# A change to a kernel

A Trainium2 kernel in raw Bass for eight cores. Each change is traced through the code before it is run; then its result is given, and at the end why.

## The inputs

From the reference program:

~~~python
kernel_name = 'mk_metaformer_d1_conv_nchw384_898b98'
~~~

The reference program's inputs, by name, type and shape, before any split over the cores:

~~~text
x: float32 [4, 384, 64, 64]
L0_conv_ln_w: float32 [96]
L0_conv_ln_b: float32 [96]
L0_conv_w_qkv: float32 [128, 96]
L0_conv_bn1_g: float32 [128]
L0_conv_bn1_b: float32 [128]
L0_conv_bn1_m: float32 [128]
L0_conv_bn1_v: float32 [128]
L0_conv_w_proj: float32 [384, 384]
L0_conv_bn2_g: float32 [384]
L0_conv_bn2_b: float32 [384]
L0_conv_bn2_m: float32 [384]
L0_conv_bn2_v: float32 [384]
L0_ffn_c_fc_1: float32 [1536, 32]
L0_ffn_c_fc_2: float32 [1, 12]
L0_ffn_c_proj_1: float32 [32, 1536]
L0_ffn_c_proj_2: float32 [12, 1]
~~~

## The kernel

This version passes the check below. Parts that the changes do not touch are left out, as marked.

~~~python
from contextlib import ExitStack
from itertools import chain
import numpy as np
import concourse.bass as bass
from concourse import mybir
F32, F16, BF16 = mybir.dt.float32, mybir.dt.float16, mybir.dt.bfloat16
ALU = mybir.AluOpType
ACT = mybir.ActivationFunctionType
AX = mybir.AxisListType
ds = bass.ds
B, C, H, W = 4, 384, 64, 64
N = H * W
CORES = 8
SHARES = CORES // B
OWN = N // SHARES
P = 128
PD, QK = 96, 16
QKV = 2 * QK + PD
KT = C // P
CH = 512
NCH = N // CH
NG = OWN // CH
TPC = CH // P
SKIP = C - PD
NT = N // P
DFF, DR, DB = 1536, 32, 12
JT = DFF // P
NSTK = 6 * QK
NROW = NSTK + 3
VP = 2 * PD + 2
VN = 2 * PD + 1
KPU = 2
NU = NT // KPU
UW = KPU * CH
RING = 4
LN_IN_EPS, LN_ATTN_EPS, LN_FFN_EPS, BN_EPS = 1e-6, 1e-5, 1e-5, 1e-5
F16_TOP = 2.0 ** 14
SKIP_SCALE = 2.0 ** 9
U_SCALE = 2.0 ** 9
W_TOP = 2.0 ** 12
TINY = 1e-30
SCALE = QK ** -0.5
EXP_SHIFT = 10 / SCALE
POOL_LOW = tuple(i for i in range(NU) if i not in (2, 7, 12))
DVE_HIGH = (2, 7)
DVE_LOW = tuple(i for i in range(NU) if i not in POOL_LOW)
ACT_HIGH = tuple(i for i in range(NU) if i not in DVE_HIGH)
NMX = TPC * NCH
LEAD = 3
SKIP_AT = (1, 3, 4, 7)
assert len(SKIP_AT) == NG
MAX_AT = [2, 0, 3, 3, 2, 2, 0, 3, 3, 3, 1, 0, 3, 3, 2, 2]
MAX_ROWS_AT = 11
FINISH_AT = (3, 5, 8, 13, 14)
LAST_FINISH_AT = (3, 5, 8, 10, 11)
assert len(FINISH_AT) == TPC + 1
MAX_EARLY = sum(MAX_AT[MAX_ROWS_AT:])
assert sum(MAX_AT) == NMX
N_QKV_LOADS, N_LOADS = 4, 14
TERMS = 3 * KT
PRODUCTS_AHEAD = (6, 6, 6, 0)
PRODUCTS_AT = [5] * 6 + [2] * 2 + [5, 5, 4, 3] + [2] * 6 + [3] * 6 + [3] * 3
assert sum(PRODUCTS_AHEAD) + sum(PRODUCTS_AT) == (NG - 1) * TPC * TERMS
DOWN_AFTER, Z_COPY_AFTER, Z_TURN_AFTER, LAST_TURN_AT = 6, 15, 19, (8, 10, 11)
EARLY_TURNS = {0: (0, 0, 5), 1: (0, 1, 4), 2: (0, 2, 5), 3: (1, 0, 4), 4: (1, 1, 5), 5: (1, 2, 4)}
EARLY_PRODUCTS, PRODUCTS_FROM = 6, 6
EARLY_OUT = (8, 9, 11, 12)
NORMALISE_AT, SPLIT_AT = 13, 15
WP_SCALED_AT, WP_HIGH_AT, WP_LOW_AT = (0, 4), (0, 8), (2, 13)
FC_HIGH_AT, FC_LOW_AT, FOLD_AT, SHIFT_AT = (1, 6), (2, 15), (3, 2), (3, 5)
MXC = NMX + 2
UP_BANKS = (0, 1, 2)
Z_BANK = 3
TILE_BANKS = (4, 5, 7)
TURN_BANK = 6
Z_AT = CH // 2
RESULTS_POOL = ((0, 1, 2, 3), (0, 1, 2, 3), (), (3,))
RESULTS_DVE = ((), (), (0, 1, 2, 3), (0, 1, 2))
LAST_STORES = (0, 3, 1, 2)
FIRST_MAX_BANKS = (4, 5, 6)
ROW_BANK, SET_UP_BANK = 3, 7
def first_max_bank(c, t):
    return FIRST_MAX_BANKS[(c * TPC + t) % len(FIRST_MAX_BANKS)]
def tile_bank(q, t):
    return TILE_BANKS[t % 2] if q == 0 else TILE_BANKS[((q - 1) * TPC + t) % len(TILE_BANKS)]
def u_bank(q):
    return Z_BANK if q == 0 else TURN_BANK
def max_tiles_at(i):
    first = sum(MAX_AT[MAX_ROWS_AT:i]) if i >= MAX_ROWS_AT else MAX_EARLY + sum(MAX_AT[:i])
    return range(first, first + MAX_AT[i])
def build(nc, A):
    ctx = ExitStack()
    with ctx:
        def sb(name, shape, dt=F32):
            return ctx.enter_context(nc.sbuf_tensor(name, shape, dt))
        def sem(name):
            return ctx.enter_context(nc.semaphore(name))
# ... lines 98 to 107 left out
        wp_raw = sb("wp_raw", [P, KT, C])
        fc_raw = sb("fc_raw", [P, DFF])
        fc1 = sb("fc1", [3 * DR, DFF], F16)
        p1t = sb("p1t", [P, JT, DR])
        p2_row = sb("p2_row", [P, C])
        sum_parts = sb("sum_parts", [P, DR])
        fold = sb("fold", [P, C])
        gelu_scale = sb("gelu_scale", [P, 1])
        binv_row = sb("binv_row", [P, C])
        shift_row = sb("shift_row", [P, C])
        tops = sb("tops", [P, 4])
        top = sb("top", [P, 8])
        col_scale = sb("col_scale", [P, KT])
        ks = sb("ks", [P, N], BF16)
        qs = sb("qs", [P, OWN], BF16)
        vs = sb("vs", [P, NT, VP], F16)
        xm_hi = sb("xm_hi", [P, NG * TPC, C], F16)
        xm_lo = sb("xm_lo", [P, NG * TPC, C], F16)
        xtok = sb("xtok", [P, NCH, TPC, C])
        wide = sb("wide", [P, N])
        xch = wide[0:PD, :]
        cent = wide[:, 0:TPC * C].rearrange("p (t c) -> p t c", t=TPC)
        xc = [half_kb.bitcast(F16).rearrange("p (k a n) -> p k a n", k=KT, a=2)
              for half_kb in (wide[:, TPC * C:2 * TPC * C], fc_raw[:, :])]
        zs = wide[:, 3072:3584]
        pool32 = sb("pool32", [P, 8192])
        p32 = pool32[:, 0:RING * UW].rearrange("p (r n) -> p r n", r=RING)
# ... lines 135 to 165 left out
        ztok = sb("ztok", [P, 2, TPC, DR])
# ... lines 167 to 180 left out
        ps = ctx.enter_context(nc.psum_tensor("ps", [P, 8, 512], F32))
        def bank16(b, dt):
            return ps[:, b, :].bitcast(dt)
# ... lines 184 to 189 left out
        tau_ready = sem("tau_ready")
        tops_ready = sem("tops_ready")
        row_copied = sem("row_copied")
        wp_scaled = sem("wp_scaled")
        wp_high = sem("wp_high")
        fc_high = sem("fc_high")
        shift_step = sem("shift_step")
        mean_scaled = sem("mean_scaled")
        wp_ready = sem("wp_ready")
        residual_ready = sem("residual_ready")
        set_up = sem("set_up")
        w_qkv_ready = sem("w_qkv_ready")
        qkv_loaded = sem("qkv_loaded")
        fc_ready = sem("fc_ready")
        x_arrived = [sem(f"x_arrived{j}") for j in range(NCH)]
        a_stat = sem("a_stat")
        a_eps = sem("a_eps")
        a_var = sem("a_var")
        a_rstd = sem("a_rstd")
# ... lines 209 to 217 left out
        skip_f = sem("skip_f")
# ... lines 219 to 238 left out
        x1_ready = sem("x1_ready")
# ... lines 240 to 242 left out
        centred = sem("centred")
        folded = sem("folded")
        c_rstd = sem("c_rstd")
        u_split = sem("u_split")
        ut_ready = sem("ut_ready")
        ut_copied = sem("ut_copied")
        h_ready = sem("h_ready")
        g_ready = sem("g_ready")
        z_ready = sem("z_ready")
        z_copied = sem("z_copied")
        down_done = sem("down_done")
        zt_ready = sem("zt_ready")
        zt_copied = sem("zt_copied")
        spread_dve = sem("spread_dve")
        spread_pool = sem("spread_pool")
        out_dve = sem("out_dve")
        out_pool = sem("out_pool")
        stored = sem("stored")
        xtok_v = A["xtok"].rearrange("(t p) c -> p t c", p=P)
        out_v = A["out"].rearrange("(t p) c -> p t c", p=P)
        block = ctx.enter_context(nc.Block())
        @block.sync
        def _(sp):
            sp.dma_start(raw_qkv[:, :], A["w_qkv"]).then_inc(qkv_loaded, 16)
            sp.dma_start(ln[:, :], A["ln"].partition_broadcast(P)).then_inc(qkv_loaded, 16)
            for j in range(NCH):
                if j == 1:
                    sp.wait_ge(qkv_loaded, 16 * N_QKV_LOADS)
                if j == 3:
                    sp.wait_ge(w_loaded, 16 * N_LOADS)
                sp.dma_start(xch[:, ds(j * CH, CH)], A["x"][:, ds(j * CH, CH)]).then_inc(x_arrived[j], 16)
                sp.dma_start(xtok[:, j, :, :], xtok_v[:, j * TPC:(j + 1) * TPC, :]).then_inc(x_arrived[j], 16)
            for q in range(NG - 1):
                if RESULTS_POOL[q]:
                    sp.wait_ge(out_pool, sum(len(r) for r in RESULTS_POOL[:q + 1]))
                if RESULTS_DVE[q]:
                    sp.wait_ge(out_dve, sum(len(r) for r in RESULTS_DVE[:q + 1]))
                sp.dma_start(out_v[:, q * TPC:(q + 1) * TPC, :], xtok[:, q, :, :]).then_inc(stored, 16)
            dve_before, pool_before = (sum(len(r) for r in of[:NG - 1]) for of in (RESULTS_DVE, RESULTS_POOL))
            for t in LAST_STORES:
                if t in RESULTS_POOL[-1]:
                    sp.wait_ge(out_pool, pool_before + RESULTS_POOL[-1].index(t) + 1)
                else:
                    sp.wait_ge(out_dve, dve_before + RESULTS_DVE[-1].index(t) + 1)
                sp.dma_start(out_v[:, (NG - 1) * TPC + t, :], xtok[:, NG - 1, t, :]).then_inc(stored, 16)
            sp.wait_ge(stored, 16 * (NG - 1 + TPC))
        @block.tensor
        def _(pe):
            mm = pe.matmul
            def set_up_qkv():
                pe.wait_ge(w1_ready, 1)
                pe.transpose(ps[0:PD, SET_UP_BANK, 0:P], w1, ident[:, :])
                mm(ps[:, ROW_BANK, 0:P], ones[:, :], diag[:, :], start=True, stop=True).then_inc(set_pe, 1)
            def set_up_scales():
                pe.wait_ge(tau_ready, 1)
                for k in range(KT):
                    mm(ps[:, ROW_BANK, k * P:(k + 1) * P], ones[:, :], diag_bn[:, k, :], start=True, stop=True)
                mm(ps[0:PD, SET_UP_BANK, 0:1], ident[:, 2 * QK:], sc[:, 3:4], start=True, stop=True)
                pe.transpose(ps[0:4, SET_UP_BANK, 8:8 + P], tops[:, :], ident[:, :]).then_inc(set_pe, 1)
            def set_up_tops():
                pe.wait_ge(tops_ready, 1)
                mm(ps[:, SET_UP_BANK, 256:260], ones[0:4, :], diag_top, start=True, stop=True).then_inc(set_pe, 1)
            def qkv_products(j):
                pe.wait_ge(x_arrived[j], 32)
                if j >= 2:
                    pe.wait_ge(qkv_scaled, j - 1)
                for t in range(TPC):
                    last = mm(ps[:, j % 2, t * QKV:(t + 1) * QKV], xch[:, j * CH + t * P:j * CH + (t + 1) * P], w_qkv[:, :],
                              start=True, stop=True)
                last.then_inc(qkv_ready, 1)
# ... lines 313 to 325 left out
            def max_tile(gq, g, idx):
                t, c = divmod(idx, NCH)
                pe.wait_ge(mx_free, gq * MXC + idx + 1)
                mm(ps[:, 4 + idx % 2, :], qs[0:NSTK, ds(g * CH + t * P, P)], ks[0:NSTK, c * CH:(c + 1) * CH],
                   start=True, stop=True).then_inc(mx_ready, 1)
            def first_max_chunk(c):
                pe.wait_ge(stk_copied, c + 1)
                for t in range(TPC):
                    n = c * TPC + t
                    pe.wait_ge(mx_free, n + 3 - len(FIRST_MAX_BANKS))
                    mm(ps[:, first_max_bank(c, t), :], qs[0:NSTK, t * P:(t + 1) * P], ks[0:NSTK, ds(c * CH, CH)],
                       start=True, stop=True).then_inc(mx_ready, 1)
            def max_rows(gq):
                pe.wait_ge(mx_free, gq * MXC + NMX + 1)
                pe.wait_ge(nm_step, (gq + 1) * 6)
                for t in range(TPC):
                    last = pe.transpose(bank16(4, BF16)[0:3, t * P:(t + 1) * P], nms[:, t, :], ident_b[:, :])
                last.then_inc(mx_ready, 1)
# ... lines 344 to 353 left out
            def values(gq, i, between=None):
                if i in POOL_LOW:
                    pe.wait_ge(low_pool, (gq + 1) * len(POOL_LOW) + (POOL_LOW.index(i) + 1))
                else:
                    pe.wait_ge(low_dve, (gq + 1) * len(DVE_LOW) + (DVE_LOW.index(i) + 1))
                if i == 0 and gq >= 1:
                    pe.wait_ge(acs_ready, gq * 2)
# ... lines 361 to 378 left out
                    def next_max():
                        if tiles and i < MAX_ROWS_AT and left >= 1:
                            max_tile(gq + 1, g + 1, tiles.pop(0))
                        if tiles and i > MAX_ROWS_AT and left >= 2:
                            max_tile(gq + 2, g + 2, tiles.pop(0))
# ... lines 384 to 414 left out
            def project(q):
                terms = [(part, k, w) for k in range(KT) for part, w in ((0, wp_hi), (0, wp_lo), (1, wp_hi))]
                for t in range(TPC):
                    bk = ps[:, tile_bank(q, t), 0:C]
                    for n, (part, k, w) in enumerate(terms):
                        if n == 0:
# ... lines 421 to 427 left out
                            elif q == 0 or q == 1 and t < 2:
                                pe.wait_ge(x1_ready, q * TPC + t - 1)
                            else:
                                pe.wait_ge(x1_ready, q * TPC + t + 1 - len(TILE_BANKS))
                        last = mm(bk, xc[q % 2][:, k, part, t * P:(t + 1) * P], w[:, k, :], start=(n == 0), stop=(n == TERMS - 1))
                        if n == TERMS - 1:
                            last.then_inc(y_ready, 1)
                        yield
            def turn_u(q):
                pe.wait_ge(u_split, (q + 1) * 4)
                if q >= 1:
                    pe.wait_ge(xt_copied, NG * KT)
                for t in range(TPC):
                    last = pe.transpose(bank16(u_bank(q), F16)[0:3 * DR, t * P:(t + 1) * P], us[:, q % 2, t, :], ident_h[:, :])
                last.then_inc(ut_ready, 1)
            def up(q, j):
                n = q * JT + j
                if j == 0:
                    pe.wait_ge(ut_copied, q + 1)
                    pe.wait_ge(wp_ready, 2)
                if n < len(UP_BANKS):
                    pe.wait_ge(xt_copied, 2 * KT + n + 1)
                pe.wait_ge(g_ready, n + 1)
                mm(ps[:, UP_BANKS[n % len(UP_BANKS)], :], fc1[:, j * P:(j + 1) * P], uc[:, q % 2, :], start=True, stop=True
                   ).then_inc(h_ready, 1)
            def down(q, r):
                pe.wait_ge(g_ready, q * JT + 4 * r + 4 + len(UP_BANKS))
                if r == 0 and q >= 1:
                    pe.wait_ge(z_copied, q)
                for c in range(4):
                    last = mm(ps[c * DR:(c + 1) * DR, Z_BANK, :], p1t[:, 4 * r + c, :], gel[:, 4 * r + c, :],
                              start=(r == 0), stop=(r == JT // 4 - 1), tile_position=(0, c * DR))
                last.then_inc(down_done, 1)
            def turn_z(q):
                pe.wait_ge(z_copied, q + 1)
                if q >= 1:
                    pe.wait_ge(zt_copied, q)
                for t in range(TPC):
                    last = mm(ps[:, TURN_BANK, Z_AT + t * DR:Z_AT + (t + 1) * DR], zs[:, t * P:(t + 1) * P], sum_parts[:, :],
                              start=True, stop=True)
                last.then_inc(zt_ready, 1)
            def phase_c():
                products = chain(*(project(q) for q in range(1, NG)))
                for n in range(NG * JT + Z_TURN_AFTER - JT + 1):
                    q, j = divmod(n, JT)
                    if j == 0 and q < NG:
                        turn_u(q)
                        for _ in range(PRODUCTS_AHEAD[q]):
                            next(products)
                    if q < NG:
                        up(q, j)
                    if n in LAST_TURN_AT:
                        turn_input(NG - 1, LAST_TURN_AT.index(n), TURN_BANK)
                    if n < len(PRODUCTS_AT):
                        for _ in range(PRODUCTS_AT[n]):
                            next(products)
                    done, step = divmod(n - DOWN_AFTER, 4)
                    if step == 0 and 0 <= done < NG * JT // 4:
                        down(*divmod(done, JT // 4))
                    if n >= Z_TURN_AFTER and (n - Z_TURN_AFTER) % JT == 0:
                        turn_z((n - Z_TURN_AFTER) // JT)
            def phase_b():
                pe.wait_ge(v_lo, NCH)
                max_rows(0)
                for i in range(LEAD):
                    scores(0, 0, i)
                    for idx in range(MAX_EARLY * i // LEAD, MAX_EARLY * (i + 1) // LEAD):
                        max_tile(1, 1, idx)
                for g in range(NG):
                    group(g, g, min(2, NG - 1 - g))
# ... lines 498 to 513 left out
        def _(act):
# ... lines 515 to 548 left out
            def skip_values(j):
# ... lines 550 to 553 left out
                for t in range(TPC):
                    last = act.activation(skip[:, s, t, :], xtok[:, j, t, PD:C], ACT.Relu,
                                          bias=skip_b[:, s, t:t + 1], scale=skip_s[:, s, t:t + 1])
                last.then_inc(skip_f, 1)
                act.wait_ge(skip_f, j + 1)
                act.activation(xm_hi[:, ds(j * TPC, TPC), PD:C], skip[:, s, :, :], ACT.Copy).then_inc(skip_hi, 1)
            def stack_k(j):
                s = j % 2
                act.wait_ge(qk_split, 3 * (j + 1))
                if j >= 2:
                    act.wait_ge(stk_turned, j - 1)
                for lo, n in ((0, 3), (3, 2), (5, 1)):
                    last = act.activation(stk[:, s, :, lo * QK:(lo + n) * QK].rearrange("p t (l c) -> p t l c", l=n),
                                          parts[:, s, :, 0:n, QK:2 * QK], ACT.Copy)
                last.then_inc(k_stacked, 1)
            def copy_stacks(j):
                act.wait_ge(stk_turned, j + 1)
                src = bank16(2, BF16)
                last = act.activation(ks[0:NROW, ds(j * CH, CH)], src[0:NROW, 0:CH], ACT.Copy)
                if j < NG:
                    last = act.activation(qs[0:NSTK, ds(j * CH, CH)], src[0:NSTK, CH:2 * CH], ACT.Copy)
                last.then_inc(stk_copied, 1)
            def exponentials(gq, i):
# ... lines 577 to 584 left out
                if j in POOL_LOW:
                    act.wait_ge(low_pool, (gq + (1 if i >= RING else 0)) * len(POOL_LOW) + (POOL_LOW.index(j) + 1))
                else:
                    act.wait_ge(low_dve, (gq + (1 if i >= RING else 0)) * len(DVE_LOW) + (DVE_LOW.index(j) + 1))
                act.activation(p32[:, i % RING, :].rearrange("p (h n) -> p h n", h=KPU), scores, ACT.Exp,
                               scale=SCALE).then_inc(exp_done, 1)
            def group(g):
                for i in range(NU):
                    exponentials(g, i)
                    if (g, i) == WP_HIGH_AT:
                        act.wait_ge(wp_scaled, 1)
                        act.activation(wp_hi[:, :, :], wp_raw[:, :, :], ACT.Copy, scale=top[:, 5:6]).then_inc(wp_high, 1)
                    if (g, i) == FC_HIGH_AT:
                        act.activation(fc1[:, :], fc_raw[0:3 * DR, :], ACT.Copy, scale=top[0:3 * DR, 7:8]).then_inc(fc_high, 1)
            def gelu(q, j):
                n = q * JT + j
                act.wait_ge(h_ready, n + 1)
                if q >= 1 and j % 4 == 0:
                    act.wait_ge(down_done, (q - 1) * (JT // 4) + j // 4 + 1)
                act.activation(gel[:, j, :], ps[:, UP_BANKS[n % len(UP_BANKS)], :], ACT.Gelu, scale=gelu_scale[:, 0:1]).then_inc(g_ready, 1)
            def copy_z(q):
                act.wait_ge(down_done, (q + 1) * (JT // 4))
                if q >= 1:
                    act.wait_ge(zt_ready, q)
                act.activation(zs[:, :], ps[:, Z_BANK, :], ACT.Copy).then_inc(z_copied, 1)
            def copy_turned(q, k, bank):
                act.wait_ge(xt_ready, q * KT + k + 1)
                act.activation(xc[q % 2][:, k, :, :].rearrange("p a n -> p (a n)"), bank16(bank, F16),
                               ACT.Copy).then_inc(xt_copied, 1)
            def phase_c():
                for k in range(KT):
                    copy_turned(2, k, UP_BANKS[k])
                for n in range(NG * JT + Z_COPY_AFTER - JT + 1):
                    q, j = divmod(n, JT)
                    if q < NG:
                        gelu(q, j)
                    if n in LAST_TURN_AT:
                        copy_turned(NG - 1, LAST_TURN_AT.index(n), TURN_BANK)
                    if n >= Z_COPY_AFTER and (n - Z_COPY_AFTER) % JT == 0:
                        copy_z((n - Z_COPY_AFTER) // JT)
            def copy_row():
                act.wait_ge(set_pe, 2)
                act.activation(binv_row[:, :], ps[:, ROW_BANK, 0:C], ACT.Copy).then_inc(row_copied, 1)
            act.wait_ge(set_dve, 1)
            act.activation(table[:, :], ones[:, 0:1], ACT.Exp)
# ... lines 630 to 647 left out
        def _(v):
# ... lines 649 to 652 left out
            def link(ins):
                steps[0] += 1
                ins.then_inc(set_dve, 1)
                v.wait_ge(set_dve, steps[0])
            def set_up_identities():
                link(v.tensor_copy(ident_h[:, :], ident[:, :]))
                link(v.tensor_copy(ident_b[:, :], ident[:, :]))
# ... lines 660 to 711 left out
            def set_up_tops():
                link(v.memset(col_scale[:, :], 1.0 / SKIP_SCALE))
                v.wait_ge(set_pe, 2)
                link(v.tensor_copy(col_scale[0:PD, 0:1], ps[0:PD, SET_UP_BANK, 0:1]))
                link(v.tensor_reduce(sc[0:4, 13:14], ps[0:4, SET_UP_BANK, 8:8 + P], AX.X, ALU.max))
                link(v.tensor_scalar(diag_top, ident[0:4, 0:4], sc[0:4, 13:14], None, ALU.mult))
                v.sem_inc(tops_ready, 1)
            def set_up_bounds():
                v.wait_ge(set_pe, 3)
                link(v.tensor_copy(top[:, 0:4], ps[:, SET_UP_BANK, 256:260]))
                link(v.tensor_scalar(top[:, 4:5], top[:, 0:1], top[:, 2:3], top[:, 3:4], ALU.mult, ALU.mult))
                v.tensor_scalar(top[:, 4:5], top[:, 4:5], TINY, 1.0 / W_TOP, ALU.max, ALU.mult)
                link(v.tensor_scalar(top[:, 6:7], top[:, 1:2], TINY, 1.0 / F16_TOP, ALU.max, ALU.mult))
                v.reciprocal(top[:, 5:6], top[:, 4:5])
                link(v.reciprocal(top[:, 7:8], top[:, 6:7]))
                v.sem_inc(set_up, 1)
            def late_set_up(at):
                if at == WP_SCALED_AT:
# ... lines 730 to 732 left out
                    last.then_inc(wp_scaled, 1)
                if at == WP_LOW_AT:
                    v.wait_ge(wp_high, 1)
                    v.scalar_tensor_tensor(wp_lo[:, :, :], wp_raw[:, :, :], top[:, 5:6], wp_hi[:, :, :],
                                           ALU.mult, ALU.subtract).then_inc(wp_ready, 1)
                if at == FC_LOW_AT:
                    v.wait_ge(fc_high, 1)
                    v.scalar_tensor_tensor(fc1[DR:2 * DR, :], fc_raw[DR:2 * DR, :], top[DR:2 * DR, 7:8], fc1[DR:2 * DR, :],
                                           ALU.mult, ALU.subtract).then_inc(wp_ready, 1)
                if at == FOLD_AT:
                    link(v.tensor_reduce(sc[:, 7:8], fold[:, :], AX.X, ALU.max, apply_absolute_value=True))
                    link(v.tensor_scalar(sc[:, 8:9], sc[:, 7:8], TINY, 1.0 / U_SCALE, ALU.max, ALU.mult))
                    link(v.reciprocal(sc[:, 9:10], sc[:, 8:9]))
                    link(v.tensor_scalar(fold[:, :], fold[:, :], sc[:, 9:10], None, ALU.mult))
                    v.tensor_tensor(gelu_scale[:, :], top[:, 6:7], sc[:, 8:9], ALU.mult).then_inc(wp_ready, 1)
                if at == SHIFT_AT:
                    v.wait_ge(shift_step, 1)
                    v.wait_ge(skip_f, 1)
                    v.tensor_tensor(xtok[:, 0, :, :], xtok[:, 0, :, :],
                                    shift_row[:, :].unsqueeze(1).to_broadcast([P, TPC, C]), ALU.add).then_inc(residual_ready, 1)
            def sums(j):
                s = j % 2
                v.wait_ge(x_arrived[j], 32)
                if j >= 2:
                    v.wait_ge(a_stat, (j - 1) * 2)
                for t in range(TPC):
                    v.bn_stats(bst[:, s, t, 0, :], xtok[:, j, t, 0:PD])
                    last = v.bn_stats(bst[:, s, t, 1, :], xtok[:, j, t, PD:C])
                last.then_inc(a_stat, 1)
            def moments(j):
                s = j % 2
                v.wait_ge(a_stat, j * 2 + 1)
                v.sem_inc(passed, 1)
                for t in range(TPC):
                    v.bn_aggr(mv[:, j, t, 0, :], bst[:, s, t, :, :].rearrange("p a n -> p (a n)"))
                    last = v.bn_aggr(mv[:, j, t, 1, :], bst[:, s, t, 0, :])
                last.then_inc(a_stat, 1)
            def input_variance(j):
                v.wait_ge(a_stat, j * 2 + 2)
                if j >= 2:
                    v.wait_ge(a_rstd, j - 1)
                v.tensor_scalar(var[:, j % 2, 0, :], mv[:, j, :, 0, 1], LN_IN_EPS, None, ALU.add).then_inc(a_eps, 1)
            def attention_variance(j):
                v.wait_ge(a_eps, j + 1)
                v.scalar_tensor_tensor(var[:, j % 2, 1, :], var[:, j % 2, 0, :], LN_ATTN_EPS, mv[:, j, :, 1, 1],
                                       ALU.mult, ALU.add).then_inc(a_var, 1)
            def bias_qk(j):
                s = j % 2
# ... lines 781 to 786 left out
                v.tensor_tensor(qkf[:, s, :, :], qkvf[:, s, :, 0:2 * QK],
                                bias_qkv[:, 0:2 * QK].unsqueeze(1).to_broadcast([P, TPC, 2 * QK]),
                                ALU.add).then_inc(qk_biased, 1)
                v.wait_ge(qk_biased, 2 * j + 1)
                v.tensor_copy(parts[:, s, :, 0, :], qkf[:, s, :, :]).then_inc(qk_biased, 1)
            def skip_scales(j):
                s = j % 2
                if j >= 2:
                    v.wait_ge(skip_f, j - 1)
                v.tensor_scalar(skip_s[:, s, :], rstd[:, j, 0, :], SKIP_SCALE, None, ALU.mult).then_inc(a_skip, 1)
                v.wait_ge(a_skip, j * 2 + 1)
                v.scalar_tensor_tensor(skip_b[:, s, :], mv[:, j, :, 0, 0], -1.0, skip_s[:, s, :],
                                       ALU.mult, ALU.mult).then_inc(a_skip, 1)
            def stack_q(j):
                s = j % 2
                v.wait_ge(qk_split, 3 * (j + 1))
                if j >= 2:
                    v.wait_ge(stk_turned, j - 1)
                for part, (lo, n) in enumerate(((0, 3), (3, 2), (5, 1))):
                    last = v.tensor_copy(stk[:, s, :, P + lo * QK:P + (lo + n) * QK].rearrange("p t (l c) -> p t l c", l=n),
                                         parts[:, s, :, part:part + 1, 0:QK].to_broadcast([P, TPC, n, QK]))
                last.then_inc(q_stacked, 1)
            def max_tile(gq, idx):
                t, c = divmod(idx, NCH)
                v.wait_ge(mx_ready, gq * (NMX + 1) + idx + 1)
                v.tensor_reduce(mxp[:, t, c:c + 1], ps[:, 4 + idx % 2, :], AX.X, ALU.max).then_inc(mx_free, 1)
            def first_max(c, t):
                v.wait_ge(mx_ready, c * TPC + t + 1)
                v.tensor_reduce(mxp[:, t, c:c + 1], ps[:, first_max_bank(c, t), :], AX.X, ALU.max).then_inc(mx_free, 1)
            def max_parts(gq):
                v.wait_ge(mx_free, gq * MXC + NMX + 2)
                v.tensor_reduce(nmr[:, :], mxp[:, :, :], AX.X, ALU.max, negate=True).then_inc(nm_step, 1)
                v.wait_ge(nm_step, gq * 6 + 1)
                v.tensor_scalar(nm[:, :], nmr[:, :], EXP_SHIFT, None, ALU.add).then_inc(nm_step, 1)
                v.wait_ge(nm_step, gq * 6 + 2)
                v.tensor_copy(nms[:, :, 0], nm[:, :]).then_inc(nm_step, 1)
                v.wait_ge(nm_step, gq * 6 + 3)
                v.tensor_tensor(nmr[:, :], nm[:, :], nms[:, :, 0], ALU.subtract).then_inc(nm_step, 1)
                v.wait_ge(nm_step, gq * 6 + 4)
                v.tensor_copy(nms[:, :, 1], nmr[:, :]).then_inc(nm_step, 1)
                v.wait_ge(nm_step, gq * 6 + 5)
                v.tensor_tensor(nms[:, :, 2], nmr[:, :], nms[:, :, 1], ALU.subtract).then_inc(nm_step, 1)
            def max_rows(gq, g):
                v.wait_ge(mx_ready, (gq + 1) * (NMX + 1))
                v.tensor_copy(qs[NSTK:NROW, ds(g * CH, CH)], bank16(4, BF16)[0:3, 0:CH]).then_inc(mx_free, 2)
            def high_low(gq, i):
# ... lines 833 to 837 left out
                if i in DVE_LOW:
                    if i in DVE_HIGH:
                        v.wait_ge(high_dve, gq * len(DVE_HIGH) + (DVE_HIGH.index(i) + 1))
                    else:
                        v.wait_ge(high_act, gq * len(ACT_HIGH) + (ACT_HIGH.index(i) + 1))
                        v.wait_ge(exp_done, n + 3)
                    v.tensor_tensor(p_lo[:, i % RING, :], p32[:, i % RING, :], p_hi[:, i % RING, :],
                                    ALU.subtract).then_inc(low_dve, 1)
            def take_accumulators(gq):
                v.wait_ge(pv_done, (gq + 1) * NU + RING)
                for h in range(2):
                    v.tensor_copy(acs[:, 2 * h:2 * h + 2, 0:VN],
                                  ps[:, 6 + h, 0:2 * VP].rearrange("p (t n) -> p t n", t=2)[:, :, 0:VN]
                                  ).then_inc(acs_ready, 1)
            def finish_group(gq, g, step):
                at = ds(g * TPC, TPC)
                if step == 0:
                    v.wait_ge(acs_ready, (gq + 1) * 2)
                    v.reciprocal(rsum[:, :], acs[:, :, PD]).then_inc(post, 1)
                    v.tensor_tensor(attn[:, :, :], acs[:, :, 0:PD], acs[:, :, PD + 1:VN], ALU.add).then_inc(post, 1)
                if step == 1:
                    v.wait_ge(post, gq * 6 + 2)
                    v.tensor_tensor(attn[:, :, :], attn[:, :, :],
                                    rsum[:, :].unsqueeze(2).to_broadcast([P, TPC, PD]), ALU.mult).then_inc(post, 1)
                if step == 2:
                    v.wait_ge(post, gq * 6 + 3)
                    v.tensor_tensor(attn[:, :, :], attn[:, :, :],
                                    bias_qkv[:, 2 * QK:].unsqueeze(1).to_broadcast([P, TPC, PD]), ALU.add).then_inc(post, 1)
                if step == 3:
                    v.wait_ge(post, gq * 6 + 4)
                    v.tensor_scalar(xm_hi[:, at, 0:PD], attn[:, :, :], 0.0, None, ALU.max).then_inc(post, 1)
                if step == 4:
                    v.wait_ge(post, gq * 6 + 5)
                    v.scalar_tensor_tensor(xm_lo[:, at, 0:PD], attn[:, :, :], 0.0, xm_hi[:, at, 0:PD],
                                           ALU.max, ALU.subtract).then_inc(post, 1)
            def group(gq, g, first, left):
                for i in range(NU):
# ... lines 875 to 895 left out
                    if left == 0 and i in EARLY_OUT:
                        residual(0, EARLY_OUT.index(i))
                    if left == 0 and i == NORMALISE_AT:
                        normalise(0)
                    if left == 0 and i == SPLIT_AT:
                        split_u(0)
            def copy_turned(q, k, bank):
                v.wait_ge(xt_ready, q * KT + k + 1)
                v.tensor_copy(xc[q % 2][:, k, :, :].rearrange("p a n -> p (a n)"),
                              bank16(bank, F16)).then_inc(xt_copied, 1)
            def residual(q, t):
                if t == 0:
                    v.wait_ge(residual_ready, q + 1)
                v.wait_ge(y_ready, q * TPC + t + 1)
                v.scalar_tensor_tensor(xtok[:, q, t, :], ps[:, tile_bank(q, t), 0:C], top[:, 4:5],
                                       xtok[:, q, t, :], ALU.mult, ALU.add).then_inc(x1_ready, 1)
                if t >= 1:
                    tile_moments(q, t - 1)
                v.wait_ge(x1_ready, q * TPC + t + 1)
                v.bn_stats(cst[:, q % 2, t, :], xtok[:, q, t, :]).then_inc(c_stat, 1)
                if t >= 1:
                    fold_tile(q, t - 1)
            def tile_moments(q, t):
                v.wait_ge(c_stat, q * TPC + t + 1)
                v.sem_inc(passed, 1)
                v.bn_aggr(cmv[:, q % 2, t, :], cst[:, q % 2, t, :]).then_inc(c_moments, 1)
            def fold_tile(q, t):
                v.wait_ge(c_moments, q * TPC + t + 1)
                v.scalar_tensor_tensor(cent[:, t, :], xtok[:, q, t, :], cmv[:, q % 2, t, 0:1], fold[:, :],
                                       ALU.subtract, ALU.mult).then_inc(centred, 1)
                v.wait_ge(centred, q * TPC + t + 1)
                v.tensor_reduce(ur[:, t, :], cent[:, t, :].rearrange("p (a b) -> p a b", b=DB), AX.X,
                                ALU.add).then_inc(folded, 1)
            def normalise(q):
                tile_moments(q, TPC - 1)
                v.wait_ge(c_moments, (q + 1) * TPC)
                v.tensor_scalar(cvar[:, q % 2, :], cmv[:, q % 2, :, 1], LN_FFN_EPS, None, ALU.add).then_inc(c_var, 1)
                fold_tile(q, TPC - 1)
            def split_u(q):
                s = q % 2
                v.wait_ge(c_rstd, q + 1)
                v.wait_ge(folded, (q + 1) * TPC)
                v.tensor_tensor(uf[:, s, :, :], ur[:, :, :],
                                crstd[:, s, :].unsqueeze(2).to_broadcast([P, TPC, DR]), ALU.mult).then_inc(u_split, 1)
                v.wait_ge(u_split, q * 4 + 1)
                v.tensor_copy(us[:, s, :, 0:DR], uf[:, s, :, :]).then_inc(u_split, 1)
                v.tensor_copy(us[:, s, :, DR:2 * DR], uf[:, s, :, :]).then_inc(u_split, 1)
                v.wait_ge(u_split, q * 4 + 2)
                v.tensor_tensor(us[:, s, :, 2 * DR:3 * DR], uf[:, s, :, :], us[:, s, :, 0:DR],
                                ALU.subtract).then_inc(u_split, 1)
            def copy_u(q):
                v.wait_ge(ut_ready, q + 1)
                v.tensor_copy(uc[:, q % 2, :], bank16(u_bank(q), F16)[0:3 * DR, 0:CH]).then_inc(ut_copied, 1)
            def copy_zt(q):
                v.wait_ge(zt_ready, q + 1)
                if q >= 2:
                    v.wait_ge(out_pool, sum(len(r) for r in RESULTS_POOL[:q - 1]))
                v.tensor_copy(ztok[:, q % 2, :, :].rearrange("p t a -> p (t a)"),
                              ps[:, TURN_BANK, Z_AT:Z_AT + TPC * DR]).then_inc(zt_copied, 1)
            def results(q):
                before = sum(len(r) for r in RESULTS_DVE[:q])
                v.wait_ge(zt_copied, q + 1)
                v.wait_ge(folded, NG * TPC)
                if before:
                    v.wait_ge(out_dve, before)
                tiles = RESULTS_DVE[q]
                for n in range(len(tiles) + 1):
                    if n < len(tiles):
                        v.tensor_tensor(cent[:, tiles[n], :].rearrange("p (a b) -> p a b", b=DB),
                                        p2_row[:, :].rearrange("p (a b) -> p a b", b=DB),
                                        ztok[:, q % 2, tiles[n], :].unsqueeze(2).to_broadcast([P, DR, DB]),
                                        ALU.mult).then_inc(spread_dve, 1)
                    if 1 <= n:
                        t = tiles[n - 1]
                        v.wait_ge(spread_dve, before + n)
                        v.tensor_tensor(xtok[:, q, t, :], cent[:, t, :], xtok[:, q, t, :], ALU.add).then_inc(out_dve, 1)
            def phase_c():
                copy_u(0)
                take_accumulators(NG - 1)
                for step in range(TPC + 1):
                    finish_group(NG - 1, NG - 1, step)
                for q in range(1, NG):
                    for t in range(TPC):
                        residual(q, t)
                        if t == 0 and q >= 2:
                            copy_u(q - 1)
                    normalise(q)
                    if q >= 2:
                        copy_zt(q - 2)
                    split_u(q)
                copy_u(NG - 1)
                for q in range(NG - 2, NG):
                    copy_zt(q)
                    results(q)
            def phase_b():
                max_parts(0)
                max_rows(0, 0)
                for idx in range(MAX_EARLY):
                    max_tile(1, idx)
                high_low(0, 0)
                for g in range(NG):
                    group(g, g, g == 0, min(2, NG - 1 - g))
# ... lines 998 to 1036 left out
        def _(g):
            g.sem_inc(low_pool, len(POOL_LOW))
            def root(out, of, powers):
                return g.tensor_tensor(out, of, powers, ALU.pow)
            def rstd_a(j):
                g.wait_ge(a_var, j + 1)
                root(rstd[:, j, :, :].rearrange("p a t -> p (a t)"), var[:, j % 2, :, :].rearrange("p a t -> p (a t)"),
                     expo[:, :]).then_inc(a_rstd, 1)
            def split_qk(j):
                s = j % 2
                g.wait_ge(qk_biased, 2 * (j + 1))
                g.tensor_tensor(rest[:, s, :, :], qkf[:, s, :, :], parts[:, s, :, 0, :], ALU.subtract).then_inc(qk_split, 1)
                g.wait_ge(qk_split, 3 * j + 1)
                g.tensor_copy(parts[:, s, :, 1, :], rest[:, s, :, :]).then_inc(qk_split, 1)
                g.wait_ge(qk_split, 3 * j + 2)
                g.tensor_tensor(parts[:, s, :, 2, :], rest[:, s, :, :], parts[:, s, :, 1, :], ALU.subtract).then_inc(qk_split, 1)
            def low_v(j):
                tiles = ds(j * TPC, TPC)
                g.wait_ge(v_hi, j + 1)
                g.tensor_tensor(vs[:, tiles, PD + 1:VN], qkvf[:, j % 2, :, 2 * QK:], vs[:, tiles, 0:PD],
                                ALU.subtract).then_inc(v_lo, 1)
            def low_skip(j):
                tiles = ds(j * TPC, TPC)
                g.wait_ge(skip_hi, j + 1)
                g.tensor_tensor(xm_lo[:, tiles, PD:C], skip[:, j % 2, :, :], xm_hi[:, tiles, PD:C],
                                ALU.subtract).then_inc(skip_lo, 1)
            def shift_residual(q):
                g.wait_ge(shift_step, 1)
                g.wait_ge(skip_f, q + 1)
                g.tensor_tensor(xtok[:, q, :, :], xtok[:, q, :, :],
                                shift_row[:, :].unsqueeze(1).to_broadcast([P, TPC, C]), ALU.add).then_inc(residual_ready, 1)
            def results(q):
                before = sum(len(r) for r in RESULTS_POOL[:q])
                g.wait_ge(zt_copied, q + 1)
                if before:
                    g.wait_ge(out_pool, before)
                for t in RESULTS_POOL[q]:
                    g.tensor_tensor(spread[:, t, :].rearrange("p (a b) -> p a b", b=DB), p2_row[:, :].rearrange("p (a b) -> p a b", b=DB),
                                    ztok[:, q % 2, t, :].unsqueeze(2).to_broadcast([P, DR, DB]), ALU.mult).then_inc(spread_pool, 1)
                for n, t in enumerate(RESULTS_POOL[q]):
                    g.wait_ge(spread_pool, before + n + 1)
                    g.tensor_tensor(xtok[:, q, t, :], spread[:, t, :], xtok[:, q, t, :], ALU.add).then_inc(out_pool, 1)
            def rstd_c(q, s):
                g.wait_ge(c_var, q + 1)
                g.tensor_tensor(crstd[:, s, :], cvar[:, s, :], expo[:, 0:TPC], ALU.pow).then_inc(c_rstd, 1)
            def low_parts(gq):
                for i in POOL_LOW:
                    if i in DVE_HIGH:
                        g.wait_ge(high_dve, gq * len(DVE_HIGH) + (DVE_HIGH.index(i) + 1))
                    else:
                        g.wait_ge(high_act, gq * len(ACT_HIGH) + (ACT_HIGH.index(i) + 1))
                    g.wait_ge(exp_done, gq * NU + i + 3)
                    g.tensor_tensor(p_lo[:, i % RING, :], p32[:, i % RING, :], p_hi[:, i % RING, :],
                                    ALU.subtract).then_inc(low_pool, 1)
# ... lines 1091 to 1094 left out
            for j in range(NCH):
# ... lines 1096 to 1105 left out
                if j - 1 in SKIP_AT:
                    low_skip(SKIP_AT.index(j - 1))
                if j == 0:
                    g.wait_ge(bn_var_ready, 2)
                    root(binv[:, 1:4], bvar[:, 1:4], expo[:, 0:3]).then_inc(set_pool, 1)
                if j == 3:
                    g.wait_ge(row_copied, 1)
                    g.tensor_tensor(bn_mean, bn_mean, binv_row[:, :], ALU.mult).then_inc(mean_scaled, 1)
                    g.wait_ge(mean_scaled, 1)
                    g.tensor_tensor(shift_row[:, :], shift_row[:, :], bn_mean, ALU.subtract).then_inc(shift_step, 1)
            for q in range(NG):
                if SKIP_AT[q] == NCH - 1:
                    low_skip(q)
            for gq in range(NG):
                low_parts(gq)
            rstd_c(0, 0)
            for q in range(1, NG):
                shift_residual(q)
            rstd_c(1, 1)
            rstd_c(2, 0)
            results(0)
            rstd_c(3, 1)
            results(1)
            results(3)
_WEIGHTS = {"L0_conv_ln_w": "ln_w", "L0_conv_ln_b": "ln_b", "L0_conv_w_qkv": "w_qkv",
            "L0_conv_bn1_g": "bn1_g", "L0_conv_bn1_b": "bn1_b", "L0_conv_bn1_m": "bn1_m", "L0_conv_bn1_v": "bn1_v",
            "L0_conv_w_proj": "w_proj", "L0_conv_bn2_g": "bn2_g", "L0_conv_bn2_b": "bn2_b", "L0_conv_bn2_m": "bn2_m",
            "L0_conv_bn2_v": "bn2_v", "L0_ffn_c_fc_1": "c_fc_1", "L0_ffn_c_fc_2": "c_fc_2",
            "L0_ffn_c_proj_1": "c_proj_1", "L0_ffn_c_proj_2": "c_proj_2"}
def shape_constants():
    return {"ident": np.eye(P, dtype=np.float32), "sum_parts": np.tile(np.eye(DR, dtype=np.float32), (P // DR, 1))}
def kernel(**inputs):
    import concourse.bacc as bacc
# ... lines 1139 to 1156 left out
    aps = {key[3:]: nc.dram_tensor(key, a.shape, mybir.dt.from_np(a.dtype), kind="ExternalInput").ap()
           for key, a in in_maps[0].items()}
    aps["out"] = nc.dram_tensor("out_0", (OWN, C), F32, kind="ExternalOutput").ap()
# ... lines 1160 to 1167 left out
~~~

## The check

Each version is built for the chip and then run in the instruction-level simulator with its race detector on. The run must end, and the outputs must be finite and agree with the reference within bounds. A version can fail by a data race, a semaphore race, a deadlock, NaN or inf, wrong values, a read of memory that it has not written, or a refusal by the build. The simulator fills memory that was never written with NaN and refuses most reads of bytes that still belong to an earlier tile.

## Change 1, to the kernel above

~~~diff
--- before.py
+++ after.py
@@ -67,22 +67,22 @@
 EARLY_OUT = (8, 9, 11, 12)
 NORMALISE_AT, SPLIT_AT = 13, 15
 WP_SCALED_AT, WP_HIGH_AT, WP_LOW_AT = (0, 4), (0, 8), (2, 13)
-FC_HIGH_AT, FC_LOW_AT, FOLD_AT, SHIFT_AT = (1, 6), (2, 15), (3, 2), (3, 5)
+FC_HIGH_AT, FC_LOW_AT, FOLD_AT = (1, 6), (2, 15), (3, 2)
 MXC = NMX + 2
 UP_BANKS = (0, 1, 2)
 Z_BANK = 3
 TILE_BANKS = (4, 5, 7)
 TURN_BANK = 6
 Z_AT = CH // 2
-RESULTS_POOL = ((0, 1, 2, 3), (0, 1, 2, 3), (), (3,))
-RESULTS_DVE = ((), (), (0, 1, 2, 3), (0, 1, 2))
-LAST_STORES = (0, 3, 1, 2)
+RESULTS_POOL = 2
 FIRST_MAX_BANKS = (4, 5, 6)
 ROW_BANK, SET_UP_BANK = 3, 7
 def first_max_bank(c, t):
     return FIRST_MAX_BANKS[(c * TPC + t) % len(FIRST_MAX_BANKS)]
 def tile_bank(q, t):
     return TILE_BANKS[t % 2] if q == 0 else TILE_BANKS[((q - 1) * TPC + t) % len(TILE_BANKS)]
+def result_bank(q, t):
+    return TILE_BANKS[((NG - 1 + q - RESULTS_POOL) * TPC + t) % len(TILE_BANKS)]
 def u_bank(q):
     return Z_BANK if q == 0 else TURN_BANK
 def max_tiles_at(i):
@@ -114,6 +114,7 @@
         fold = sb("fold", [P, C])
         gelu_scale = sb("gelu_scale", [P, 1])
         binv_row = sb("binv_row", [P, C])
+        p2_parts = binv_row
         shift_row = sb("shift_row", [P, C])
         tops = sb("tops", [P, 4])
         top = sb("top", [P, 8])
@@ -196,7 +197,8 @@
         shift_step = sem("shift_step")
         mean_scaled = sem("mean_scaled")
         wp_ready = sem("wp_ready")
-        residual_ready = sem("residual_ready")
+        shift_added = [sem(f"shift_added{q}") for q in range(NG)]
+        p2_ready = sem("p2_ready")
         set_up = sem("set_up")
         w_qkv_ready = sem("w_qkv_ready")
         qkv_loaded = sem("qkv_loaded")
@@ -253,7 +255,7 @@
         down_done = sem("down_done")
         zt_ready = sem("zt_ready")
         zt_copied = sem("zt_copied")
-        spread_dve = sem("spread_dve")
+        result_ready = sem("result_ready")
         spread_pool = sem("spread_pool")
         out_dve = sem("out_dve")
         out_pool = sem("out_pool")
@@ -273,17 +275,13 @@
                 sp.dma_start(xch[:, ds(j * CH, CH)], A["x"][:, ds(j * CH, CH)]).then_inc(x_arrived[j], 16)
                 sp.dma_start(xtok[:, j, :, :], xtok_v[:, j * TPC:(j + 1) * TPC, :]).then_inc(x_arrived[j], 16)
             for q in range(NG - 1):
-                if RESULTS_POOL[q]:
-                    sp.wait_ge(out_pool, sum(len(r) for r in RESULTS_POOL[:q + 1]))
-                if RESULTS_DVE[q]:
-                    sp.wait_ge(out_dve, sum(len(r) for r in RESULTS_DVE[:q + 1]))
+                if q < RESULTS_POOL:
+                    sp.wait_ge(out_pool, (q + 1) * TPC)
+                else:
+                    sp.wait_ge(out_dve, (q + 1 - RESULTS_POOL) * TPC)
                 sp.dma_start(out_v[:, q * TPC:(q + 1) * TPC, :], xtok[:, q, :, :]).then_inc(stored, 16)
-            dve_before, pool_before = (sum(len(r) for r in of[:NG - 1]) for of in (RESULTS_DVE, RESULTS_POOL))
-            for t in LAST_STORES:
-                if t in RESULTS_POOL[-1]:
-                    sp.wait_ge(out_pool, pool_before + RESULTS_POOL[-1].index(t) + 1)
-                else:
-                    sp.wait_ge(out_dve, dve_before + RESULTS_DVE[-1].index(t) + 1)
+            for t in range(TPC):
+                sp.wait_ge(out_dve, (NG - 1 - RESULTS_POOL) * TPC + t + 1)
                 sp.dma_start(out_v[:, (NG - 1) * TPC + t, :], xtok[:, NG - 1, t, :]).then_inc(stored, 16)
             sp.wait_ge(stored, 16 * (NG - 1 + TPC))
         @block.tensor
@@ -460,6 +458,18 @@
                 last.then_inc(down_done, 1)
             def turn_z(q):
                 pe.wait_ge(z_copied, q + 1)
+                if q >= RESULTS_POOL:
+                    if q == RESULTS_POOL:
+                        pe.wait_ge(p2_ready, 1)
+                    for t in range(TPC):
+                        n = NG * TPC + (q - RESULTS_POOL) * TPC + t
+                        if n - len(TILE_BANKS) < NG * TPC:
+                            pe.wait_ge(x1_ready, n + 1 - len(TILE_BANKS))
+                        else:
+                            pe.wait_ge(out_dve, n + 1 - len(TILE_BANKS) - NG * TPC)
+                        last = mm(ps[:, result_bank(q, t), 0:C], zs[:, t * P:(t + 1) * P], p2_parts[:, :], start=True, stop=True)
+                        last.then_inc(result_ready, 1)
+                    return
                 if q >= 1:
                     pe.wait_ge(zt_copied, q)
                 for t in range(TPC):
@@ -604,8 +614,10 @@
                 act.activation(gel[:, j, :], ps[:, UP_BANKS[n % len(UP_BANKS)], :], ACT.Gelu, scale=gelu_scale[:, 0:1]).then_inc(g_ready, 1)
             def copy_z(q):
                 act.wait_ge(down_done, (q + 1) * (JT // 4))
-                if q >= 1:
+                if 1 <= q <= RESULTS_POOL:
                     act.wait_ge(zt_ready, q)
+                if q > RESULTS_POOL:
+                    act.wait_ge(result_ready, (q - RESULTS_POOL) * TPC)
                 act.activation(zs[:, :], ps[:, Z_BANK, :], ACT.Copy).then_inc(z_copied, 1)
             def copy_turned(q, k, bank):
                 act.wait_ge(xt_ready, q * KT + k + 1)
@@ -745,11 +757,9 @@
                     link(v.reciprocal(sc[:, 9:10], sc[:, 8:9]))
                     link(v.tensor_scalar(fold[:, :], fold[:, :], sc[:, 9:10], None, ALU.mult))
                     v.tensor_tensor(gelu_scale[:, :], top[:, 6:7], sc[:, 8:9], ALU.mult).then_inc(wp_ready, 1)
-                if at == SHIFT_AT:
-                    v.wait_ge(shift_step, 1)
-                    v.wait_ge(skip_f, 1)
-                    v.tensor_tensor(xtok[:, 0, :, :], xtok[:, 0, :, :],
-                                    shift_row[:, :].unsqueeze(1).to_broadcast([P, TPC, C]), ALU.add).then_inc(residual_ready, 1)
+                    v.tensor_tensor(p2_parts[:, :].rearrange("p (a b) -> p a b", b=DB),
+                                    p2_row[:, :].rearrange("p (a b) -> p a b", b=DB),
+                                    sum_parts[:, :].unsqueeze(2).to_broadcast([P, DR, DB]), ALU.mult).then_inc(p2_ready, 1)
             def sums(j):
                 s = j % 2
                 v.wait_ge(x_arrived[j], 32)
@@ -905,7 +915,7 @@
                               bank16(bank, F16)).then_inc(xt_copied, 1)
             def residual(q, t):
                 if t == 0:
-                    v.wait_ge(residual_ready, q + 1)
+                    v.wait_ge(shift_added[q], 16)
                 v.wait_ge(y_ready, q * TPC + t + 1)
                 v.scalar_tensor_tensor(xtok[:, q, t, :], ps[:, tile_bank(q, t), 0:C], top[:, 4:5],
                                        xtok[:, q, t, :], ALU.mult, ALU.add).then_inc(x1_ready, 1)
@@ -948,27 +958,13 @@
                 v.tensor_copy(uc[:, q % 2, :], bank16(u_bank(q), F16)[0:3 * DR, 0:CH]).then_inc(ut_copied, 1)
             def copy_zt(q):
                 v.wait_ge(zt_ready, q + 1)
-                if q >= 2:
-                    v.wait_ge(out_pool, sum(len(r) for r in RESULTS_POOL[:q - 1]))
                 v.tensor_copy(ztok[:, q % 2, :, :].rearrange("p t a -> p (t a)"),
                               ps[:, TURN_BANK, Z_AT:Z_AT + TPC * DR]).then_inc(zt_copied, 1)
             def results(q):
-                before = sum(len(r) for r in RESULTS_DVE[:q])
-                v.wait_ge(zt_copied, q + 1)
-                v.wait_ge(folded, NG * TPC)
-                if before:
-                    v.wait_ge(out_dve, before)
-                tiles = RESULTS_DVE[q]
-                for n in range(len(tiles) + 1):
-                    if n < len(tiles):
-                        v.tensor_tensor(cent[:, tiles[n], :].rearrange("p (a b) -> p a b", b=DB),
-                                        p2_row[:, :].rearrange("p (a b) -> p a b", b=DB),
-                                        ztok[:, q % 2, tiles[n], :].unsqueeze(2).to_broadcast([P, DR, DB]),
-                                        ALU.mult).then_inc(spread_dve, 1)
-                    if 1 <= n:
-                        t = tiles[n - 1]
-                        v.wait_ge(spread_dve, before + n)
-                        v.tensor_tensor(xtok[:, q, t, :], cent[:, t, :], xtok[:, q, t, :], ALU.add).then_inc(out_dve, 1)
+                for t in range(TPC):
+                    v.wait_ge(result_ready, (q - RESULTS_POOL) * TPC + t + 1)
+                    v.tensor_tensor(xtok[:, q, t, :], ps[:, result_bank(q, t), 0:C], xtok[:, q, t, :],
+                                    ALU.add).then_inc(out_dve, 1)
             def phase_c():
                 copy_u(0)
                 take_accumulators(NG - 1)
@@ -984,8 +980,7 @@
                         copy_zt(q - 2)
                     split_u(q)
                 copy_u(NG - 1)
-                for q in range(NG - 2, NG):
-                    copy_zt(q)
+                for q in range(RESULTS_POOL, NG):
                     results(q)
             def phase_b():
                 max_parts(0)
@@ -1063,18 +1058,17 @@
             def shift_residual(q):
                 g.wait_ge(shift_step, 1)
                 g.wait_ge(skip_f, q + 1)
-                g.tensor_tensor(xtok[:, q, :, :], xtok[:, q, :, :],
-                                shift_row[:, :].unsqueeze(1).to_broadcast([P, TPC, C]), ALU.add).then_inc(residual_ready, 1)
+                g.dma_start(xtok[:, q, :, :], shift_row[:, :].unsqueeze(1).to_broadcast([P, TPC, C]),
+                            accum_op=ALU.add).then_inc(shift_added[q], 16)
             def results(q):
-                before = sum(len(r) for r in RESULTS_POOL[:q])
                 g.wait_ge(zt_copied, q + 1)
-                if before:
-                    g.wait_ge(out_pool, before)
-                for t in RESULTS_POOL[q]:
+                if q >= 1:
+                    g.wait_ge(out_pool, q * TPC)
+                for t in range(TPC):
                     g.tensor_tensor(spread[:, t, :].rearrange("p (a b) -> p a b", b=DB), p2_row[:, :].rearrange("p (a b) -> p a b", b=DB),
-                                    ztok[:, q % 2, t, :].unsqueeze(2).to_broadcast([P, DR, DB]), ALU.mult).then_inc(spread_pool, 1)
-                for n, t in enumerate(RESULTS_POOL[q]):
-                    g.wait_ge(spread_pool, before + n + 1)
+                                    ztok[:, q, t, :].unsqueeze(2).to_broadcast([P, DR, DB]), ALU.mult).then_inc(spread_pool, 1)
+                for t in range(TPC):
+                    g.wait_ge(spread_pool, q * TPC + t + 1)
                     g.tensor_tensor(xtok[:, q, t, :], spread[:, t, :], xtok[:, q, t, :], ALU.add).then_inc(out_pool, 1)
             def rstd_c(q, s):
                 g.wait_ge(c_var, q + 1)
@@ -1113,20 +1107,21 @@
                     g.tensor_tensor(bn_mean, bn_mean, binv_row[:, :], ALU.mult).then_inc(mean_scaled, 1)
                     g.wait_ge(mean_scaled, 1)
                     g.tensor_tensor(shift_row[:, :], shift_row[:, :], bn_mean, ALU.subtract).then_inc(shift_step, 1)
+                if j == 5:
+                    for q in range(NG - 1):
+                        shift_residual(q)
             for q in range(NG):
                 if SKIP_AT[q] == NCH - 1:
                     low_skip(q)
+            shift_residual(NG - 1)
             for gq in range(NG):
                 low_parts(gq)
             rstd_c(0, 0)
-            for q in range(1, NG):
-                shift_residual(q)
             rstd_c(1, 1)
             rstd_c(2, 0)
             results(0)
             rstd_c(3, 1)
             results(1)
-            results(3)
 _WEIGHTS = {"L0_conv_ln_w": "ln_w", "L0_conv_ln_b": "ln_b", "L0_conv_w_qkv": "w_qkv",
             "L0_conv_bn1_g": "bn1_g", "L0_conv_bn1_b": "bn1_b", "L0_conv_bn1_m": "bn1_m", "L0_conv_bn1_v": "bn1_v",
             "L0_conv_w_proj": "w_proj", "L0_conv_bn2_g": "bn2_g", "L0_conv_bn2_b": "bn2_b", "L0_conv_bn2_m": "bn2_m",
~~~

### Trace

**Step 1. The diff in order.**
- Constants: `SHIFT_AT` goes. `RESULTS_POOL` becomes the number 2. `RESULTS_DVE` and `LAST_STORES` go. `result_bank` is added over banks 4, 5, 7.
- `p2_parts = binv_row`: a second name for a [128, 384] F32 buffer.
- Semaphores: four `shift_added` and `p2_ready` replace `residual_ready`; `result_ready` replaces `spread_dve`.
- SP: the store waits are rewritten.
- PE `turn_z`: for q >= 2 it multiplies `zs` by `p2_parts` into a result bank.
- ACT `copy_z`: new waits before `zs` is overwritten.
- DVE: `late_set_up` writes `p2_parts` and drops the shift add; `residual` waits on `shift_added[q]`; `copy_zt` loses a wait; `results` reads PSUM.
- Pool: `shift_residual` becomes an accumulating DMA issued at j == 5 and after the loop; `results` runs for q = 0, 1 only.

Partly left out: `late_set_up`, `group`, `skip_values`, `turn_input`, `kernel`. Nothing is assumed about their unseen lines.

**Step 2. Does the early shift overtake a reader of `xtok[:, q]`?**
Printed readers before `residual` are `sums(q)` on DVE and `skip_values(q)` on ACT. At j = 5 Pool first runs `low_skip(2)`, because `SKIP_AT.index(4)` is 2, and waits `skip_hi >= 3`. ACT raises `skip_hi` only after its own `act.wait_ge(skip_f, j + 1)`. The DMA for q = 0, 1, 2 then waits `skip_f` 1, 2, 3, which are already met. For q = 3, `SKIP_AT[3]` is 7 = NCH-1, so `low_skip(3)` after the loop precedes `shift_residual(3)`, which waits `skip_f >= 4`.

The DVE read ends before `a_stat`, then `moments`, `a_eps`, `a_var`; Pool's `rstd_a` waits `a_var`. The original load is covered, since `sums` waits `x_arrived[j], 32`. Both readers are ordered before the DMA.

**Step 3. Is the source complete, and is the DMA legal?**
`shift_row` is last written by Pool at j = 3 with `shift_step`, and `g.wait_ge(shift_step, 1)` precedes each issue. No later printed write touches it. Accumulation requires the GpSimd queue, which is used here. Both sides are F32, so there is no cast. The source repeats a row with step 0; the Trainium skill's DMA page allows a repeating source and objects only to a destination that names an element twice, and each destination element is named once.

The same page warns that an accumulate beside another access of the same bytes can lose a write. The four destinations are disjoint groups, each has its own semaphore, and the next access to a group is `residual`, behind `v.wait_ge(shift_added[q], 16)`. Each semaphore gets exactly one increment of 16, so no other DMA can fill the count. Each partition moves four runs of 384 elements, 512 runs in all, which is small.

**Step 4. Is every group shifted exactly once?**
The loop at j == 5 covers 0, 1, 2, and the call after it covers 3. The DVE add for group 0 and the later Pool loop are both removed. One addition each; the arithmetic is unchanged.

**Step 5. Who still uses `binv_row` when `p2_parts` is written at (3, 2)?**
ACT writes it in `copy_row`; Pool reads it at j = 3 into `mean_scaled`, then waits on that semaphore itself. Pool reaches `low_parts` only afterwards, PE waits `low_pool` in `values`, and DVE has waited `pv_done` in `take_accumulators` for earlier groups by (3, 2). So the Pool read is finished. The lines around `wp_scaled` are left out; any DVE read there at (0, 4) is followed by `wp_scaled`, ACT's `wp_high` and DVE's wait on `wp_high` at (2, 13).

The inputs `p2_row` and `sum_parts` are loaded tensors. If they count among the 14 loads on `w_loaded`, SP waits for those before issuing `x_arrived[3]`, which DVE waits on. Shapes: [P, 32, 12] from [P, 32, 12] and [P, 32, 1] broadcast, all starting at partition 0.

**Step 6. Does the matmul give the old value?**
`sum_parts[p, a]` is 1 where p % 32 == a. Hence `p2_parts[p, 12a+b]` is `p2_row[a, b]` at those four partitions and 0 elsewhere. The product with `zs[:, t*P:(t+1)*P]` is [128 tokens, 384], the sum of four partitions of z times p2. That equals the former `ztok` times `p2_row`.

**Step 7. Can the result banks collide?**
Project tiles for q >= 1 use sequence indices 0 to 11 modulo 3. Results for q = 2 use index 12 + t: banks 4, 5, 7, 4. Those for q = 3 use 16 + t: 5, 7, 4, 5. The rotation continues.
- n = 16, bank 4: waits `x1_ready >= 14`, so tile 13, the last user (index 9, bank 4), is read out.
- n = 18, bank 7: waits `x1_ready >= 16`, so tile 15 (index 11) is read out.
- n = 19, bank 4: n - 3 = 16, so it waits `out_dve >= 1`, the read of n = 16.
- n = 23, bank 5: waits `out_dve >= 5`, the read of n = 20, also bank 5.

Every PE write follows the DVE read of the same bank. The removed `zt_copied` wait belonged to bank 6, which these tiles no longer use.

**Step 8. Do PE, ACT and DVE block each other?**
PE calls `turn_z` at n = 19, 31, 43, 55. DVE runs `copy_zt(0)` in round 2, `copy_zt(1)` in round 3, then `split_u(3)`, `copy_u(3)`, `results(2)`, `results(3)`. PE at n = 36 needs `split_u(3)`, which needs only turn 31. At n = 43 the first three matmuls need no result from DVE; `result_ready` rises after each matmul, so DVE consumes the first and lets the fourth go. The same pairing carries n = 20 to 23.

ACT `copy_z(2)` waits `zt_ready >= 2`, from n = 31. `copy_z(3)`, at its step 51, waits `result_ready >= 4`, from n = 43. That protects all four reads of `zs`. No cycle appears.

**Step 9. `results`, `ztok` and the stores.**
DVE takes one PSUM input and one SBUF input, within the one-PSUM-input rule. The dropped `folded` wait guarded `cent`, no longer written here; `split_u(3)` has waited `folded >= 16` anyway, which covers reads of `xtok`. `ztok` slots 0 and 1 are each written once, so the `out_pool` wait in `copy_zt` has nothing left to protect. Pool's `results(1)` waits `out_pool >= 4` before reusing `spread`.

SP waits `out_pool` 4 and 8, `out_dve` 4, then 5 to 8. DVE raises `out_dve` eight times in that order. The final count 16 * 7 = 112 matches seven stores.

**Step 10. Weighing.**
No fault follows from the printed lines. The riskiest new access is the accumulating DMA into `xtok` during the first phase; `g.wait_ge(skip_f, q + 1)` closes it ahead and `v.wait_ge(shift_added[q], 16)` closes it behind. The reuse of `binv_row` comes next, closed by Pool's own wait on `mean_scaled` and the later `low_pool` chain. The forecast is that this version should pass.

Verdict before the run: it passes the check (chance of passing: 85 in 100).

### Result

The version passed the check. It also gave the right result on a Trainium2 chip.

## Why change 1 passed

A near version failed with a semaphore race:

~~~text
SemaphoreRace: DVE (I-3739) waits for semaphore $115 shift_added >= 16, which can be met by Pool (I-4090) (incremented it to 16) and also by Pool (I-4117) (incremented it to 64): on hardware the wait may pass after either.
~~~

From that version to this one:

~~~diff
--- before.py
+++ after.py
@@ -198,5 +198,5 @@
         mean_scaled = sem("mean_scaled")
         wp_ready = sem("wp_ready")
-        shift_added = sem("shift_added")
+        shift_added = [sem(f"shift_added{q}") for q in range(NG)]
         p2_ready = sem("p2_ready")
         set_up = sem("set_up")
@@ -916,5 +916,5 @@
             def residual(q, t):
                 if t == 0:
-                    v.wait_ge(shift_added, 16 * (q + 1))
+                    v.wait_ge(shift_added[q], 16)
                 v.wait_ge(y_ready, q * TPC + t + 1)
                 v.scalar_tensor_tensor(xtok[:, q, t, :], ps[:, tile_bank(q, t), 0:C], top[:, 4:5],
@@ -1060,5 +1060,5 @@
                 g.wait_ge(skip_f, q + 1)
                 g.dma_start(xtok[:, q, :, :], shift_row[:, :].unsqueeze(1).to_broadcast([P, TPC, C]),
-                            accum_op=ALU.add).then_inc(shift_added, 16)
+                            accum_op=ALU.add).then_inc(shift_added[q], 16)
             def results(q):
                 g.wait_ge(zt_copied, q + 1)
~~~

The riskiest new access is the accumulating `g.dma_start(xtok[:, q, :, :], ...)`. Pool issues groups 0, 1 and 2 at `j == 5` and group 3 after the loop, with no printed wait on an earlier one's completion, so several can be in flight. DVE then reads and rewrites the same bytes in `residual`. Behind the DMA, `shift_added = [sem(f"shift_added{q}") for q in range(NG)]` keeps it right: each semaphore receives one `then_inc(shift_added[q], 16)`, so `v.wait_ge(shift_added[q], 16)` can only mean that group q has landed.

The near version differs in those lines alone. One `shift_added` took four increments of 16, reaching 64, and the waits were `16 * (q + 1)`. The message says that the wait for 16 can be met by I-4090 (to 16) and by I-4117 (to 64); likely these are the shifts of groups 0 and 3. The rule comes from the Trainium skill's DMA page: when two DMAs in flight share a semaphore, early engine completions of the later one can fill the count, so each needs its own where a wait is for one of them alone. The near version's effect on a chip is not run.

In the earlier passing kernel the shift was a DVE or Pool `tensor_tensor` that raised `residual_ready` by 1, so no DMA counts mixed. Of the other new accesses, those to the result banks and to `zs` are closed by waits on `x1_ready`, `out_dve`, `result_ready` and `z_copied`, and PE's read of `p2_parts` by its wait on `p2_ready`.

The trace in hindsight. Step 3 decided it: each semaphore gets exactly one increment of 16, "so no other DMA can fill the count". The near version's message confirms that this was the exposed point.

Step 8 is false where it says "the first three matmuls need no result from DVE": for n = 16, 17 and 18 they wait `x1_ready` 14, 15 and 16, which DVE raises in `residual`. No cycle follows, since those residuals precede `split_u(3)`.

Step 2 rested on the left-out call of `rstd_a`, and step 5 on which loads count on `w_loaded` and on the left-out group code. The simulator pass and the right chip result support both. Recounting the bank rotation, the `turn_z` trips 19, 31, 43, 55 and the total of 112 gives the trace's values.

To carry over. When engine adds become several DMAs that may be in flight together and a consumer waits for each one, check that each DMA has its own completion semaphore; short of the full count, a running total on a shared one does not show which DMA has landed.
